# Cross-attention with layer norm, followed by top-3 routed two-layer expert feed-forward

A Trainium2 kernel in raw Bass, and a series of changes to it. Each change is traced through the code, then its result is given.

The kernel handles 16 tiles of 128 tokens in two phases: cross-attention against 64 keys per batch, then a feed-forward layer in which three routers weigh twelve experts. PE does the projections, transposes and expert products in eight PSUM banks. ACT copies high parts out of PSUM and applies exp and Gelu, while DVE does statistics, low parts, top-3 selection and the weighted sums. Pool prepares constants, inverse deviations, low weight parts and half of the block-diagonal keys, and SP streams the expert weights through a ring of three and stores the results. Each engine runs its own program, and counting semaphores such as `setup_dve`, `q_ready`, `route` and `acc` order every hand-over between engines.

## The inputs

The reference program's inputs, by name, type and shape:

~~~text
x: float32 [2, 1024, 256]
ctx_1024: float32 [2, 64, 256]
mask_BxSxS2_ik1: int32 [2, 1024, 64]
L0_xattn_Wq: float32 [256, 256]
L0_xattn_bq: float32 [256]
L0_xattn_Wk: float32 [256, 256]
L0_xattn_bk: float32 [256]
L0_xattn_Wv: float32 [256, 256]
L0_xattn_bv: float32 [256]
L0_xattn_Wo: float32 [256, 256]
L0_xattn_bo: float32 [256]
L0_ffn_P_w: float32 [64, 256]
L0_ffn_U1: float32 [12, 64]
L0_ffn_U2: float32 [12, 64]
L0_ffn_U3: float32 [12, 64]
L0_ffn_W1: float32 [12, 256, 256]
L0_ffn_W2: float32 [12, 256, 256]
L0_ffn_b2: float32 [12, 256]
~~~

## The kernel

This version passes the check below. Parts that the changes do not touch are left out, as marked.

~~~python
from contextlib import ExitStack
import concourse.bass as bass
from concourse import mybir
ALU = mybir.AluOpType
ACT = mybir.ActivationFunctionType
AX_X = mybir.AxisListType.X
F32 = mybir.dt.float32
F32R = mybir.dt.float32r
BF16 = mybir.dt.bfloat16
I32 = mybir.dt.int32
U32 = mybir.dt.uint32
P = 128
MASKED = -2.0 ** 99
LN_EPS = 1e-5
EULER = 2.718281828459045
TOP_K = 3
def xattn_ffn_kernel(nc: bass.Bass, x, mask, ctx_t, wq_t, bq, wk_t, bk, wv_t, bv, wo_t, bo,
                     p_w, u_t, w1_t, w2_t, b2, out):
    BATCH, SEQ, D = x.shape
    KEYS = mask.shape[2]
    HEADS = 16
    DK = D // HEADS
    C = D // P
    TPB = SEQ // P
    T = BATCH * TPB
    EXPERTS = w1_t.shape[1]
    PAIRS = EXPERTS // 2
    ROUTES = 3 * EXPERTS
    HPC = P // DK
    HP = HEADS // 2
    VW = DK + 1
    CHUNKS = 2 * PAIRS
    RING = 3
    SCALE = float(DK) ** -0.5
    assert 2 * KEYS == P and C == 2 and EXPERTS % 2 == 0 and CHUNKS == T - 4
    def later(t, n):
        return not isinstance(t, int) or t >= n
    def slot1(t):
        return 0 if isinstance(t, int) and t == 0 else 2 * t - 1
    def slot2(t):
        return 2 * T - 1 if isinstance(t, int) and t == T - 1 else 2 * t + 2
    KBD = 5 + 2 * C
    V_SET = KBD + 2 * BATCH
    SETUP = V_SET + 2
    FIRST = 2
    ROW = 32
    SUMS = EXPERTS + 1
    BANK = (0, 1, 2, 3, 4, 6)
    ROUTE_Z, ROUTE_TOP, ROUTE_EXP, ROUTE_INDEX, ROUTE_STEPS = 1, 4, 5, 8, 14
    with ExitStack() as ctx:
        def sb(name, shape, dt=F32):
            return ctx.enter_context(nc.sbuf_tensor(name, shape, dt))
        def sem(name):
            return ctx.enter_context(nc.semaphore(name))
# ... lines 55 to 132 left out
        banks = ctx.enter_context(nc.psum_tensor("banks", [P, 8, 512], F32))
        ps_s = banks[:, 0:2, :].rearrange("p b (h k) -> p (b h) k", k=KEYS)
        ps_pt = banks[:, 2:4, :].rearrange("p b n -> p (b n)").rearrange("p (j t) -> p j t", t=P)
        ps_v = banks[:, 4, 0:HP * 2 * VW]
        ps_x = banks[:, 5, 0:D].rearrange("p (c t) -> p c t", c=C)
        ps_a = banks[:, 6, 0:D].rearrange("p (c t) -> p c t", c=C)
        ps_o = banks[:, 6, 0:D]
        ps_q = banks[:, 7, 0:D].rearrange("p (c t) -> p c t", c=C)
        ps_o_last = banks[:, 7, P:P + D]
        ps_g = banks[:, 6, 0:C * ROUTES].rearrange("p (c r) -> p c r", c=C)
        ps_t = banks[:, 5, 0:D].rearrange("p (c t) -> p c t", c=C)
        ps_c3 = banks[0:3 * ROW, 7, 0:P]
        ps_y = banks[:, 7, P:P + D]
        ps_z = banks[:, 7, P + D:P + D + ROUTES]
        def is_last(t):
            return isinstance(t, int) and t == T - 1
        def h_buffers(t):
            return (xf_h, xf_l) if is_last(t) else (h_h, h_l)
        def weights2(t):
            return c_new if is_last(t) else c_cur
        x_in = [sem(f"x_in{i}") for i in range(3)]
        k_in, q_in, v_in, o_in, ffn_in = (sem(n) for n in ("k_in", "q_in", "v_in", "o_in", "ffn_in"))
        mask_in = [sem(f"mask_in{b}") for b in range(BATCH)]
        ctx_in, bq_in = sem("ctx_in"), sem("bq_in")
        w_in = [sem(f"w_in{r}") for r in range(RING)]
        bv_in, bo_in = sem("bv_in"), sem("bo_in")
        consts_set = sem("consts_set")
        setup_dve = sem("setup_dve")
        kt_done, v_done, g_done = sem("kt_done"), sem("v_done"), sem("g_done")
        ident_b_set, wo_hi, wo_lo = sem("ident_b_set"), sem("wo_hi"), sem("wo_lo")
        mask_set, kbd1_set, b2_hi = sem("mask_set"), sem("kbd1_set"), sem("b2_hi")
        w_hi = sem("w_hi")
        w_split = sem("w_split")
        var_ready, rstd_ready = sem("var_ready"), sem("rstd_ready")
        xb_ready = sem("xb_ready")
        bn_done, stats_ready, xn_ready = sem("bn_done"), sem("stats_ready"), sem("xn_ready")
        xt_done, xt_copied = sem("xt_done"), sem("xt_copied")
# ... lines 170 to 194 left out
        def _(sp):
            sp.dma_start(x_all[:, 0:FIRST, :], x_dram[0][:, 0:FIRST, :]).then_inc(x_in[0], 16)
            sp.dma_start(wk_sb[:, :, :], rows(wk_t)).then_inc(k_in, 16)
            sp.dma_start(wq_sb[:, :, :], rows(wq_t)).then_inc(q_in, 16)
            for b in range(BATCH):
                sp.dma_start(mask_all[:, b * TPB:(b + 1) * TPB, :], mask_dram[b]).then_inc(mask_in[b], 16)
            sp.dma_start(wv_sb[:, :, :], rows(wv_t)).then_inc(v_in, 16)
            sp.dma_start(x_all[:, FIRST:TPB, :], x_dram[0][:, FIRST:TPB, :]).then_inc(x_in[1], 16)
            sp.dma_start(wo_sb[:, :, :], rows(wo_t)).then_inc(o_in, 16)
            sp.dma_start(pw_sb[:, :], p_w).then_inc(ffn_in, 16)
            sp.dma_start(u_sb[:, :], u_t).then_inc(ffn_in, 16)
            for i in range(3):
                sp.dma_start(b2_sb[i * ROW:i * ROW + EXPERTS, :], b2).then_inc(ffn_in, 16)
            sp.dma_start(x_all[:, TPB:T, :], x_dram[1]).then_inc(x_in[2], 16)
            for n in range(CHUNKS):
                layer, pair = n // PAIRS, n % PAIRS
                if n >= RING:
                    sp.wait_ge(w_split, n - RING + 1)
                sp.dma_start(stage[:, n % RING, :, :],
                             w_dram[layer][:, :, pair * 2 * D:(pair + 1) * 2 * D]).then_inc(w_in[n % RING], 16)
            def store(b, j, sums):
                sp.wait_ge(acc, sums)
                sp.dma_start(out_dram[:, b, j, :], x_all[:, j + b * TPB, :]).then_inc(stored, 16)
            for b in range(BATCH):
                with sp.Fori(0, TPB if b < BATCH - 1 else TPB - 1) as j:
                    store(b, j, 2 * SUMS * j + (2 * SUMS * b * TPB + 3 * SUMS))
            store(BATCH - 1, TPB - 1, 2 * SUMS * T)
            sp.wait_ge(stored, 16 * T)
        @block.gpsimd
        def _(pool):
            pool.memset(ident[:, :], 0.0).then_inc(consts_set, 1)
            pool.memset(ones[:, :], 1.0).then_inc(consts_set, 1)
            pool.memset(head_of[:, :], 1.0).then_inc(consts_set, 1)
            pool.memset(minus_half[:, :], -0.5).then_inc(consts_set, 1)
            pool.memset(eps[:, :], LN_EPS).then_inc(consts_set, 1)
            pool.memset(euler[:, :], EULER).then_inc(consts_set, 1)
            pool.iota(iota_e[:, :], pattern=[[1, EXPERTS]], base=0, channel_multiplier=0,
                      allow_small_or_imprecise_dtypes=True).then_inc(consts_set, 1)
            pool.wait_ge(consts_set, 7)
            pool.affine_select(out=ident[:, :], in_=ident[:, :], compare_op=ALU.not_equal, fill=1.0, base=0,
                               pattern=[[-1, P]], channel_multiplier=1).then_inc(consts_set, 1)
            pool.affine_select(out=head_of[:, :], in_=head_of[:, :], compare_op=ALU.is_ge, fill=0.0, base=0,
                               pattern=[[-DK, HPC]], channel_multiplier=1).then_inc(consts_set, 1)
            pool.wait_ge(consts_set, 9)
            pool.affine_select(out=head_of[:, :], in_=head_of[:, :], compare_op=ALU.is_ge, fill=0.0, base=DK - 1,
                               pattern=[[DK, HPC]], channel_multiplier=-1).then_inc(consts_set, 1)
            pool.memset(b2_hhl[:, :].bitcast(F32), 0.0).then_inc(consts_set, 1)
            pool.memset(c3_hlh[:, :, :], 0.0).then_inc(consts_set, 1)
            pool.memset(v_ext[:, :, :, :], 0.0).then_inc(consts_set, 1)
            pool.wait_ge(consts_set, 13)
            for side in range(2):
                pool.memset(v_ext[side * KEYS:(side + 1) * KEYS, :, :, side * VW + DK], 1.0).then_inc(consts_set, 1)
            pool.wait_ge(consts_set, 15)
            def inverse_deviation(t, stats, var, out_sem):
                pool.wait_ge(stats, t + 1)
                pool.tensor_tensor(var_eps[:, :], mean_var[:, 1:2], eps[:, :], ALU.add).then_inc(var, 1)
                pool.wait_ge(var, t + 1)
                pool.tensor_tensor(rstd[:, :], var_eps[:, :], minus_half[:, :], ALU.pow).then_inc(out_sem, 1)
            def add_output_bias(t):
                pool.wait_ge(xn_ready, t + 1)
                pool.tensor_tensor(x_all[:, t, :], x_all[:, t, :], bo_sb[:, :], ALU.add).then_inc(xb_ready, 1)
            def split_weights(n, slot):
                pool.wait_ge(w_hi, n + 1)
                pool.tensor_tensor(w_l[:, n, :, :], stage[:, slot, :, :], w_h[:, n, :, :].bitcast(F32),
                                   ALU.subtract).then_inc(w_split, 1)
            def attention(t):
                inverse_deviation(t, stats_ready, var_ready, rstd_ready)
                add_output_bias(t - 1)
            def mask_keys(b):
                pool.wait_ge(mask_in[b], 16)
                pool.tensor_scalar(mask_bias[:, b * TPB:(b + 1) * TPB, :], mask_all[:, b * TPB:(b + 1) * TPB, :],
                                   0, MASKED, ALU.is_equal, ALU.mult).then_inc(mask_set, 1)
            def place_keys(c):
                for dst, src in ((kbd_h, kt_h), (kbd_l, kt_l)):
                    pool.tensor_tensor(dst[:, c, 1, :, :],
                                       src[:, c, KEYS:2 * KEYS].unsqueeze(1).to_broadcast([P, HPC, KEYS]),
                                       head_of[:, :].unsqueeze(2).to_broadcast([P, HPC, KEYS]),
                                       ALU.mult).then_inc(kbd1_set, 1)
            inverse_deviation(0, stats_ready, var_ready, rstd_ready)
            inverse_deviation(1, stats_ready, var_ready, rstd_ready)
            mask_keys(0)
            inverse_deviation(2, stats_ready, var_ready, rstd_ready)
            pool.wait_ge(bo_in, 16)
            add_output_bias(0)
            add_output_bias(1)
            pool.wait_ge(setup_dve, 5)
            place_keys(0)
            attention(3)
            place_keys(1)
            pool.wait_ge(wo_hi, 1)
            pool.tensor_tensor(wo_l[:, :, :], wo_sb[:, :, :], wo_h[:, :, :].bitcast(F32),
                               ALU.subtract).then_inc(wo_lo, 1)
            attention(4)
            mask_keys(1)
            with pool.Fori(0, CHUNKS // RING - 1) as g:
# ... lines 290 to 292 left out
            for n in range(CHUNKS - RING, CHUNKS):
                if n < CHUNKS - 1:
                    attention(n + 5)
                else:
                    add_output_bias(T - 1)
                    inverse_deviation(0, stats2_ready, var2_ready, rstd2_ready)
                split_weights(n, n % RING)
            def exponentials(t):
                pool.wait_ge(route, ROUTE_STEPS * t + ROUTE_EXP)
                pool.tensor_tensor(top_e[:, :], euler[:, :], top_d[:, :, :].rearrange("p r k -> p (r k)"),
                                   ALU.pow).then_inc(e_ready, 1)
            def split_c3(t):
                if is_last(t):
                    pool.wait_ge(route, ROUTE_STEPS * T)
                else:
                    pool.wait_ge(c_moved, t + 1)
                if later(t, 1):
                    pool.wait_ge(c3t_done, t)
                pool.tensor_tensor(c3_hlh[:, 0:3:2, 0:EXPERTS].bitcast(F32R),
                                   weights2(t)[:, 2:3, :].to_broadcast([P, 2, EXPERTS]),
                                   ones[:, 0:2 * EXPERTS].rearrange("p (k e) -> p k e", k=2),
                                   ALU.mult).then_inc(c3_hi, 1)
                pool.wait_ge(c3_hi, t + 1)
                pool.tensor_tensor(c3_hlh[:, 1, 0:EXPERTS], weights2(t)[:, 2, :], c3_hlh[:, 0, 0:EXPERTS],
                                   ALU.subtract).then_inc(c3_lo, 1)
            exponentials(0)
            inverse_deviation(1, stats2_ready, var2_ready, rstd2_ready)
            exponentials(1)
            split_c3(0)
            with pool.Fori(2, T) as t:
# ... lines 323 to 325 left out
            split_c3(T - 1)
        @block.scalar
        def _(act):
            act.dma_start(ctx_sb[:, :, :], rows(ctx_t)).then_inc(ctx_in, 16)
            act.dma_start(bk_sb[:, :], bk).then_inc(ctx_in, 16)
            act.dma_start(bq_sb[:, :], bq).then_inc(bq_in, 16)
            act.dma_start(bv_sb[:, :], bv.partition_broadcast(P)).then_inc(bv_in, 16)
            act.dma_start(bo_sb[:, :], bo.partition_broadcast(P)).then_inc(bo_in, 16)
            def copy_xt(t):
                act.wait_ge(xt_done, t + 1)
                if later(t, 1):
                    act.wait_ge(q_done, t)
                nc.scalar.activation(xn_t[:, :, :], ps_x, ACT.Copy).then_inc(xt_copied, 1)
            def q_high(t):
                act.wait_ge(q_done, t + 1)
                if later(t, 1):
                    act.wait_ge(s_done, t)
                for c in range(C):
                    nc.scalar.activation(q_h[:, c, :], ps_q[:, c, :], ACT.Identity,
                                         bias=bq_sb[:, c:c + 1]).then_inc(q_hi, 1)
            def exp_scores(t):
                act.wait_ge(s_ready, t + 1)
                if later(t, 1):
                    act.wait_ge(pt_done, 2 * t)
                nc.scalar.activation(prob[:, :, :], s_d[:, :, :], ACT.Exp).then_inc(p_ready, 1)
# ... lines 351 to 358 left out
            def a_high(t):
                act.wait_ge(at_done, t + 1)
                if later(t, 1):
                    act.wait_ge(o_done, t)
                nc.scalar.activation(a_h[:, :, :], ps_a, ACT.Copy).then_inc(a_hi, 1)
            def copy_xf(t):
# ... lines 365 to 370 left out
                nc.scalar.activation(xf_h[:, :, :], xf_t[:, :, :], ACT.Copy).then_inc(xf_hi, 1)
            act.wait_ge(consts_set, 8)
            nc.scalar.activation(ident_b[:, :], ident[:, :], ACT.Copy).then_inc(ident_b_set, 1)
            copy_xt(0)
# ... lines 375 to 382 left out
            act.wait_ge(ffn_in, 80)
            act.wait_ge(consts_set, 11)
            for i in range(3):
                r = slice(i * ROW, i * ROW + EXPERTS)
                nc.scalar.activation(b2_hhl[r, :], b2_sb[r, :], ACT.Copy).then_inc(b2_hi, 1)
            copy_pt(0)
            q_high(2)
            exp_scores(1)
            copy_xt(3)
            def attention(t):
                copy_pt(t)
                a_high(t - 1)
                q_high(t + 2)
                exp_scores(t + 1)
            def split_weights(g, r):
                act.wait_ge(w_in[r], g * 16 + 16)
                nc.scalar.activation(w_h[:, g * RING + r, :, :], stage[:, r, :, :], ACT.Copy).then_inc(w_hi, 1)
# ... lines 400 to 419 left out
            def h_high(t):
                act.wait_ge(ht_done, t + 1)
                nc.scalar.activation(h_buffers(t)[0][:, :, :], ps_t, ACT.Copy).then_inc(h_hi, 1)
            def copy_c3t(t):
                act.wait_ge(c3t_done, t + 1)
                nc.scalar.activation(c3_t[:, :], ps_c3, ACT.Copy).then_inc(c3t_copied, 1)
            def gelu(t, acc_count):
                act.wait_ge(acc, acc_count)
                if later(t, 1):
                    act.wait_ge(ht_done, t)
                nc.scalar.activation(h[:, :], h_in[:, :], ACT.Gelu).then_inc(h_ready, 1)
            gelu(0, SUMS)
            def experts(t):
                h_high(t)
                copy_c3t(t)
                gelu(t + 1, SUMS * 2 * (t + 1))
                copy_xf(t + 2)
# ... lines 437 to 445 left out
        def _(dve):
            def statistics(t, src, done, ready):
                dve.bn_stats(bn[:, :], src[:, t, :]).then_inc(done, 1)
                dve.wait_ge(done, t + 1)
                dve.memset(waited[:, :], 0.0)
                dve.bn_aggr(mean_var[:, :], bn[:, :]).then_inc(ready, 1)
            def normalise(t, src, dst, rstd_sem, ready):
                dve.wait_ge(rstd_sem, t + 1)
                dve.tensor_scalar(dst[:, :], src[:, t, :], mean_var[:, 0:1], rstd[:, 0:1],
                                  ALU.subtract, ALU.mult).then_inc(ready, 1)
            def stats1(t):
                statistics(t, x_all, bn_done, stats_ready)
            def normalise1(t):
                if later(t, 1):
                    dve.wait_ge(xt_done, t)
                normalise(t, x_all, xn, rstd_ready, xn_ready)
            def normalise2(t):
                dve.wait_ge(xft_done, t)
                normalise(t, x_all, xf, rstd2_ready, xf_ready)
            def q_low(t):
                dve.wait_ge(q_hi, C * t + C)
                if later(t, 1):
                    dve.wait_ge(s_done, t)
                for c in range(C):
                    ins = dve.scalar_tensor_tensor(out=q_l[:, c, :], in0=ps_q[:, c, :], scalar=bq_sb[:, c:c + 1],
                                                   in1=q_h[:, c, :].bitcast(F32), op0=ALU.add, op1=ALU.subtract)
                ins.then_inc(q_ready, 1)
            def max_scores(t):
                dve.wait_ge(s_done, t + 1)
                dve.tensor_reduce(s_max[:, :], ps_s, AX_X, ALU.max).then_inc(s_maxed, 1)
            def subtract_max(t):
                if later(t, 1):
                    dve.wait_ge(p_ready, t)
                dve.wait_ge(s_maxed, t + 1)
                dve.tensor_tensor(s_d[:, :, :], ps_s, s_max[:, :].unsqueeze(2).to_broadcast([P, HEADS, KEYS]),
                                  ALU.subtract).then_inc(s_ready, 1)
            def divide_by_sum(t):
# ... lines 483 to 488 left out
                dve.tensor_tensor(a_n[:, :].rearrange("p (h v) -> p h v", v=DK), pv[:, :, 0:DK],
                                  r_sum[:, :].unsqueeze(2).to_broadcast([P, HEADS, DK]),
                                  ALU.mult).then_inc(a_ready, 1)
            def a_low(t):
                dve.wait_ge(a_hi, t + 1)
                if later(t, 1):
                    dve.wait_ge(o_done, t)
                dve.tensor_tensor(a_l[:, :, :], ps_a, a_h[:, :, :].bitcast(F32), ALU.subtract).then_inc(a_lo, 1)
            def add_attention(t):
                dve.wait_ge(o_done, t + 1)
                dve.wait_ge(xb_ready, t + 1)
                o = ps_o_last if is_last(t) else ps_o
                dve.tensor_tensor(x_all[:, t, :], o, x_all[:, t, :], ALU.add).then_inc(x2_ready, 1)
            dve.wait_ge(x_in[0], 16)
            stats1(0)
            normalise1(0)
            stats1(1)
            dve.wait_ge(ctx_in, 32)
            dve.tensor_copy(ctx_dup[:, :, :, :, :],
                            ctx_sb[:, :, :].rearrange("p c (b k) -> p (c b) k", b=BATCH).unsqueeze(2)
                            .to_broadcast([P, C * BATCH, 2, KEYS])).then_inc(setup_dve, 1)
            dve.wait_ge(kt_done, 1)
            for c in range(C):
                dve.tensor_scalar(kt[:, c, :], banks[:, 0, c * P:(c + 1) * P], bk_sb[:, c:c + 1], SCALE,
                                  ALU.add, ALU.mult).then_inc(setup_dve, 1)
            dve.wait_ge(setup_dve, 3)
            dve.tensor_copy(kt_h[:, :, :].bitcast(F32R), kt[:, :, :]).then_inc(setup_dve, 1)
            dve.wait_ge(setup_dve, 4)
            dve.tensor_tensor(kt_l[:, :, :], kt[:, :, :], kt_h[:, :, :], ALU.subtract).then_inc(setup_dve, 1)
            normalise1(1)
            dve.wait_ge(setup_dve, 5)
            dve.wait_ge(consts_set, 10)
            for c in range(C):
                for dst, src in ((kbd_h, kt_h), (kbd_l, kt_l)):
                    dve.tensor_tensor(dst[:, c, 0, :, :],
                                      src[:, c, 0:KEYS].unsqueeze(1).to_broadcast([P, HPC, KEYS]),
                                      head_of[:, :].unsqueeze(2).to_broadcast([P, HPC, KEYS]),
                                      ALU.mult).then_inc(setup_dve, 1)
            q_low(0)
            dve.wait_ge(x_in[1], 16)
            stats1(2)
            dve.wait_ge(consts_set, 15)
            dve.wait_ge(bv_in, 16)
            dve.wait_ge(v_done, 1)
            for b in range(BATCH):
                for side in range(2):
                    r = slice(side * KEYS, (side + 1) * KEYS)
                    v = banks[r, 2 + b, 0:D].rearrange("p (j s v) -> p j s v", s=2, v=DK)[:, :, side, :]
                    bias = bv_sb[r, :].rearrange("p (j s v) -> p j s v", s=2, v=DK)[:, :, side, :]
                    dve.tensor_tensor(v_ext[r, b, :, side * VW:side * VW + DK], v, bias,
                                      ALU.add).then_inc(setup_dve, 1)
            normalise1(2)
            stats1(3)
            max_scores(0)
            subtract_max(0)
            q_low(1)
            max_scores(1)
            subtract_max(1)
            q_low(2)
            normalise1(3)
            dve.wait_ge(g_done, 1)
            dve.tensor_copy(g[:, :, :], ps_g).then_inc(setup_dve, 1)
            divide_by_sum(0)
            stats1(4)
            dve.wait_ge(b2_hi, 3)
            r = slice(2 * ROW, 2 * ROW + EXPERTS)
            dve.tensor_tensor(b2_hhl[r, :], b2_sb[r, :], b2_hhl[r, :].bitcast(F32),
                              ALU.subtract).then_inc(setup_dve, 1)
            def attention(t):
                max_scores(t + 1)
                subtract_max(t + 1)
                a_low(t - 1)
                q_low(t + 2)
                normalise1(t + 3)
                divide_by_sum(t)
                add_attention(t - 1)
# ... lines 565 to 570 left out
            attention(T - 4)
            def xf_low(t):
                dve.wait_ge(xf_hi, t + 1)
                dve.tensor_tensor(xf_l[:, :, :], xf_t[:, :, :], xf_h[:, :, :].bitcast(F32), ALU.subtract).then_inc(xf_lo, 1)
            def h_low(t):
                dve.wait_ge(h_hi, t + 1)
                high, low = h_buffers(t)
                dve.tensor_tensor(low[:, :, :], ps_t, high[:, :, :].bitcast(F32), ALU.subtract).then_inc(h_lo, 1)
            def find_top(t):
                n = ROUTE_STEPS * t
                dve.wait_ge(z_done, t + 1)
                dve.tensor_copy(z_sb[:, :, :].rearrange("p r e -> p (r e)"), ps_z).then_inc(route, 1)
                dve.wait_ge(route, n + ROUTE_Z)
                dve.memset(waited[:, :], 0.0)
                for r in range(3):
                    dve.max(top[:, r, :], z_sb[:, r, :]).then_inc(route, 1)
                dve.wait_ge(route, n + ROUTE_TOP)
                if later(t, 1):
                    dve.wait_ge(e_ready, t)
                dve.tensor_tensor(top_d[:, :, :], top[:, :, 0:TOP_K],
                                  top[:, :, 0:1].to_broadcast([P, 3, TOP_K]), ALU.subtract).then_inc(route, 1)
                for r in range(3):
                    dve.max_index(top_i[:, r, :], top[:, r, :], z_sb[:, r, :]).then_inc(route, 1)
            def combine_weights(t):
                n = ROUTE_STEPS * t + ROUTE_INDEX
                dve.wait_ge(route, n)
                dve.tensor_tensor(at_e[:, :, :, :],
                                  top_i[:, :, 0:TOP_K].unsqueeze(2).to_broadcast([P, 3, EXPERTS, TOP_K]),
                                  iota_e[:, :].unsqueeze(1).unsqueeze(3).to_broadcast([P, 3, EXPERTS, TOP_K]),
                                  ALU.is_equal).then_inc(route, 1)
                dve.wait_ge(e_ready, t + 1)
                e = top_e[:, :].rearrange("p (r k) -> p r k", r=3)
                dve.tensor_reduce(e_sum[:, :], e, AX_X, ALU.add).then_inc(route, 1)
                dve.wait_ge(route, n + 2)
                dve.reciprocal(e_rec[:, :], e_sum[:, :]).then_inc(route, 1)
                dve.wait_ge(route, n + 3)
                dve.tensor_tensor(top_w[:, :, :], e, e_rec[:, :].unsqueeze(2).to_broadcast([P, 3, TOP_K]),
                                  ALU.mult).then_inc(route, 1)
                dve.wait_ge(route, n + 4)
                dve.tensor_tensor(w_at_e[:, :, :, :], at_e[:, :, :, :],
                                  top_w[:, :, :].unsqueeze(2).to_broadcast([P, 3, EXPERTS, TOP_K]),
                                  ALU.mult).then_inc(route, 1)
                dve.wait_ge(route, n + 5)
                if later(t, 1):
                    dve.wait_ge(c_moved, t)
                dve.tensor_reduce(c_new[:, :, :], w_at_e[:, :, :, :], AX_X, ALU.add).then_inc(route, 1)
            def move_weights(t):
                dve.wait_ge(route, ROUTE_STEPS * (t + 1))
                if later(t, 1):
                    dve.wait_ge(c3t_done, t)
                    dve.wait_ge(acc, SUMS * (2 * t + 1))
                dve.tensor_copy(c_cur[:, :, :], c_new[:, :, :]).then_inc(c_moved, 1)
            def sum_pair(slot, pair, weights, sums, added):
                dve.wait_ge(pair_done, PAIRS * slot + pair + 1)
                for e in (2 * pair, 2 * pair + 1):
                    product = banks[:, BANK[pair], (e % 2) * D:(e % 2 + 1) * D]
                    if pair == 0 and e >= added:
                        dve.tensor_scalar(sums[e % 2][:, :], product, weights[:, e:e + 1], None,
                                          ALU.mult).then_inc(acc, 1)
                        continue
                    if pair > 0:
                        dve.wait_ge(acc, SUMS * slot + e - 1)
                    dve.scalar_tensor_tensor(out=sums[e % 2][:, :], in0=product, scalar=weights[:, e:e + 1],
                                             in1=sums[e % 2][:, :], op0=ALU.mult, op1=ALU.add).then_inc(acc, 1)
            def last_sum(slot, sums, dst):
                dve.wait_ge(acc, SUMS * slot + EXPERTS)
                dve.tensor_tensor(dst, sums[0][:, :], sums[1][:, :], ALU.add).then_inc(acc, 1)
            def layer1_pairs(t, pairs, last=True):
                for pair in pairs:
                    if pair == 0:
                        dve.wait_ge(route, ROUTE_STEPS * (t + 1))
                    if pair == 0 and later(t, 1):
                        dve.wait_ge(h_ready, t)
                    sum_pair(slot1(t), pair, c_new[:, 0, :], sum1, 0)
                    if pair == PAIRS - 1 and last:
                        last_sum(slot1(t), sum1, h_in[:, :])
            def start_layer2(t):
                dve.wait_ge(y_done, t + 1)
                if is_last(t):
                    dve.wait_ge(acc, SUMS * slot2(t))
                dve.tensor_tensor(sum2[0][:, :], ps_y, x_all[:, t, :], ALU.add).then_inc(y_added, 1)
                dve.wait_ge(y_added, t + 1)
                if not is_last(t):
                    dve.wait_ge(c_moved, t + 1)
            def layer2_pairs(t, pairs):
                for pair in pairs:
                    sum_pair(slot2(t), pair, weights2(t)[:, 1, :], sum2, 1)
                    if pair == PAIRS - 1:
                        last_sum(slot2(t), sum2, x_all[:, t, :])
# ... lines 660 to 676 left out
            normalise2(1)
            layer1_pairs(0, range(0, 2))
            a_low(T - 2)
            divide_by_sum(T - 1)
            add_attention(T - 2)
            layer1_pairs(0, range(2, 3))
            a_low(T - 1)
            layer1_pairs(0, range(3, PAIRS), last=False)
            add_attention(T - 1)
            xf_low(1)
            last_sum(0, sum1, h_in[:, :])
            find_top(1)
            move_weights(0)
            combine_weights(1)
            def experts(t, ahead=True):
                if ahead:
                    statistics(t + 2, x_all, bn2_done, stats2_ready)
                layer1_pairs(t + 1, range(0, 3))
                if ahead:
                    normalise2(t + 2)
                layer1_pairs(t + 1, range(3, 4))
                h_low(t)
                layer1_pairs(t + 1, range(4, PAIRS))
                start_layer2(t)
                layer2_pairs(t, range(0, 1))
                if ahead:
                    xf_low(t + 2)
                layer2_pairs(t, range(1, 4))
                if ahead:
                    find_top(t + 2)
                else:
                    h_low(t + 1)
                layer2_pairs(t, range(4, PAIRS))
                if ahead:
                    move_weights(t + 1)
                    combine_weights(t + 2)
            experts(0)
            with dve.Fori(1, T - 2) as t:
                experts(t)
            experts(T - 2, ahead=False)
            start_layer2(T - 1)
            layer2_pairs(T - 1, range(PAIRS))
        @block.tensor
        def _(pe):
            def split_product(dst, left, right):
                (lh, ll), (rh, rl) = left, right
                terms = [(c, a, b) for c in range(C) for a, b in ((lh, rh), (ll, rh), (lh, rl))]
                for i, (c, a, b) in enumerate(terms):
                    ins = pe.matmul(dst, a(c), b(c), start=(i == 0), stop=(i == len(terms) - 1))
                return ins
            def whole(w):
                return lambda c: w[:, c, :]
            def keys_project():
                pe.wait_ge(k_in, 16)
                pe.wait_ge(ctx_in, 32)
                for m in range(C):
                    for c in range(C):
                        ins = pe.matmul(banks[:, 0, m * P:(m + 1) * P], wk_sb[:, c, m * P:(m + 1) * P],
                                        ctx_sb[:, c, :], start=(c == 0), stop=(c == C - 1))
                ins.then_inc(kt_done, 1)
            def values_project():
                pe.wait_ge(v_in, 16)
                pe.wait_ge(setup_dve, 1)
                for b in range(BATCH):
                    for c in range(C):
                        ins = pe.matmul(banks[:, 2 + b, 0:D], ctx_dup[:, c, b, :, :].rearrange("p s k -> p (s k)"),
                                        wv_sb[:, c, :], start=(c == 0), stop=(c == C - 1))
                ins.then_inc(v_done, 1)
            def router_weights():
                pe.wait_ge(ffn_in, 80)
                for c in range(C):
                    ins = pe.matmul(ps_g[:, c, :], pw_sb[:, c * P:(c + 1) * P],
                                    u_sb[:, :], start=True, stop=True)
                ins.then_inc(g_done, 1)
            def transpose_x(t):
                pe.wait_ge(xn_ready, t + 1)
                if later(t, 1):
                    pe.wait_ge(xt_copied, t)
                for c in range(C):
                    ins = pe.transpose(ps_x[:, c, :], xn[:, c * P:(c + 1) * P], ident[:, :])
                ins.then_inc(xt_done, 1)
            def queries(t):
                pe.wait_ge(xt_copied, t + 1)
                if later(t, 1):
                    pe.wait_ge(q_ready, t)
                for m in range(C):
                    for c in range(C):
                        ins = pe.matmul(ps_q[:, m, :], wq_sb[:, c, m * P:(m + 1) * P], xn_t[:, c, :],
                                        start=(c == 0), stop=(c == C - 1))
                ins.then_inc(q_done, 1)
            def scores(t, b):
                pe.wait_ge(q_ready, t + 1)
                if later(t, 1):
                    pe.wait_ge(s_ready, t)
                for c in range(C):
                    kh = kbd_h[:, c, b, :, :].rearrange("p h k -> p (h k)")
                    kl = kbd_l[:, c, b, :, :].rearrange("p h k -> p (h k)")
                    pe.matmul(banks[:, c, :].rearrange("p (h k) -> p h k", k=KEYS), ident_b[:, :],
                              mask_bias[:, t, :].unsqueeze(1).to_broadcast([P, HPC, KEYS]), start=True, stop=False)
                    pe.matmul(banks[:, c, :], q_h[:, c, :], kh, start=False, stop=False)
                    pe.matmul(banks[:, c, :], q_l[:, c, :], kh, start=False, stop=False)
                    ins = pe.matmul(banks[:, c, :], q_h[:, c, :], kl, start=False, stop=True)
                ins.then_inc(s_done, 1)
            def transpose_probs(t):
                pe.wait_ge(p_ready, t + 1)
                if later(t, 1):
                    pe.wait_ge(pt_copied, 2 * t)
                for half in range(2):
                    for j in range(half * HP // 2, (half + 1) * HP // 2):
                        ins = pe.transpose(ps_pt[:, j, :], prob[:, 2 * j:2 * j + 2, :].rearrange("p h k -> p (h k)"),
                                           ident[:, :])
                    ins.then_inc(pt_done, 1)
            def weigh_values(t, b):
                if later(t, 1):
                    pe.wait_ge(a_ready, t)
                for half in range(2):
                    pe.wait_ge(pt_copied, 2 * t + half + 1)
                    for j in range(half * HP // 2, (half + 1) * HP // 2):
                        ins = pe.matmul(ps_v[:, j * 2 * VW:(j + 1) * 2 * VW], prob_t[:, j, :], v_ext[:, b, j, :],
                                        start=True, stop=True)
                ins.then_inc(pv_done, 1)
            def transpose_a(t):
                pe.wait_ge(a_ready, t + 1)
                if later(t, 1):
                    pe.wait_ge(x2_ready, t)
                for c in range(C):
                    ins = pe.transpose(ps_a[:, c, :], a_n[:, c * P:(c + 1) * P], ident[:, :])
                ins.then_inc(at_done, 1)
            def output_project(t):
                if isinstance(t, int) and t == 0:
                    pe.wait_ge(wo_lo, 1)
                pe.wait_ge(a_lo, t + 1)
                o = ps_o_last if is_last(t) else ps_o
                split_product(o, (whole(a_h), whole(a_l)), (whole(wo_h), whole(wo_l))).then_inc(o_done, 1)
            def transpose_xf(t):
                pe.wait_ge(xf_ready, t + 1)
                if later(t, 2):
                    pe.wait_ge(h_lo, t - 1)
                else:
                    pe.wait_ge(xf_copied if t else xt_copied, 1 if t else T)
                for c in range(C):
                    ins = pe.transpose(ps_t[:, c, :], xf[:, c * P:(c + 1) * P], ident[:, :])
                ins.then_inc(xft_done, 1)
# ... lines 820 to 835 left out
            def transpose_c3(t):
                pe.wait_ge(c3_lo, t + 1)
                if later(t, 1):
                    pe.wait_ge(y_added, t)
                pe.transpose(ps_c3, c3_hlh[:, :, :].rearrange("p k r -> p (k r)"), ident[:, :]).then_inc(c3t_done, 1)
            def expert_bias(t):
                pe.wait_ge(c3t_copied, t + 1)
                pe.matmul(ps_y, c3_t[:, :], b2_hhl[:, :], start=True, stop=True).then_inc(y_done, 1)
            def expert_pairs(slot, pairs, left, layer):
                for pair in pairs:
                    if later(slot, 1):
                        pe.wait_ge(acc, SUMS * slot - SUMS + 2 * pair + 2)
                    n = layer * PAIRS + pair
                    split_product(banks[:, BANK[pair], :], left,
                                  (lambda c: w_h[:, n, c, :], lambda c: w_l[:, n, c, :])).then_inc(pair_done, 1)
            xf_parts, h_parts = (whole(xf_h), whole(xf_l)), (whole(h_h), whole(h_l))
            pe.wait_ge(consts_set, 8)
            transpose_x(0)
            keys_project()
            pe.wait_ge(q_in, 16)
            queries(0)
            transpose_x(1)
            values_project()
            pe.wait_ge(setup_dve, KBD)
            pe.wait_ge(mask_set, 1)
            pe.wait_ge(ident_b_set, 1)
            scores(0, 0)
            queries(1)
            router_weights()
            transpose_x(2)
            scores(1, 0)
            pe.wait_ge(setup_dve, V_SET)
            transpose_probs(0)
            queries(2)
            weigh_values(0, 0)
            transpose_x(3)
            pe.wait_ge(setup_dve, V_SET + 1)
            def attention(t, b, b_next):
                scores(t + 1, b_next)
                transpose_probs(t)
                transpose_a(t - 1)
                queries(t + 2)
                weigh_values(t, b)
                output_project(t - 1)
            attention(1, 0, 0)
            transpose_x(4)
            pe.wait_ge(kbd1_set, 2 * C)
            pe.wait_ge(mask_set, BATCH)
            pe.wait_ge(setup_dve, SETUP)
            with pe.Fori(2, T - 3) as t:
                attention(t, t // TPB, (t + 1) // TPB)
                transpose_x(t + 3)
            attention(T - 3, BATCH - 1, BATCH - 1)
# ... lines 889 to 894 left out
            output_project(T - 3)
            pe.wait_ge(w_split, PAIRS)
            pe.wait_ge(s_ready, T)
            pe.wait_ge(xf_lo, 1)
# ... lines 899 to 912 left out
            def experts(t, ahead=True):
                pe.wait_ge(xf_lo, t + 2)
                expert_pairs(slot1(t + 1), range(0, 3), xf_parts, 0)
                transpose_h(t)
                transpose_c3(t)
                expert_pairs(slot1(t + 1), range(3, PAIRS), xf_parts, 0)
                expert_bias(t)
                pe.wait_ge(h_lo, t + 1)
                if ahead:
                    transpose_xf(t + 2)
                expert_pairs(slot2(t), range(0, 3), h_parts, 1)
                if ahead:
                    logits(t + 2)
                else:
                    transpose_h(t + 1)
                    transpose_c3(t + 1)
                expert_pairs(slot2(t), range(3, PAIRS), h_parts, 1)
# ... lines 930 to 936 left out
_INS = ["x", "mask", "ctx_t", "wq_t", "bq", "wk_t", "bk", "wv_t", "bv", "wo_t", "bo", "p_w", "u_t", "w1_t", "w2_t", "b2"]
_OUTS = [((2, 1024, 256), "float32")]
def kernel(x, ctx_1024, mask_BxSxS2_ik1, L0_xattn_Wq, L0_xattn_bq, L0_xattn_Wk, L0_xattn_bk, L0_xattn_Wv,
# ... lines 940 to 961 left out
    for name in _INS:
        a = _np.ascontiguousarray(laid_out[name])
        arrays[f"in_{name}_dram"] = a
        args.append(nc.dram_tensor(f"in_{name}_dram", a.shape, _mybir.dt.from_np(a.dtype), kind="ExternalInput").ap())
    for i, (shape, dtype) in enumerate(_OUTS):
        dt = _mybir.dt.from_np(_np.dtype(dtype))
        args.append(nc.dram_tensor(f"out_{i}_dram", shape, dt, kind="ExternalOutput").ap())
# ... lines 969 to 972 left out
~~~

## The check

Each version is built for the chip and then run in the instruction-level simulator with its race detector on. The run must end, and the outputs must be finite and agree with the reference within bounds. A version can fail by a data race (a PSUM bank conflict among them), a semaphore race, a deadlock, NaN or inf, wrong values, a read of memory that it has not written, or a refusal by the build. The simulator fills memory that was never written with NaN and refuses most reads of bytes that still belong to an earlier tile.

## Change 1, to the kernel above

~~~diff
--- before.py
+++ after.py
@@ -39,7 +39,7 @@
         return 0 if isinstance(t, int) and t == 0 else 2 * t - 1
     def slot2(t):
         return 2 * T - 1 if isinstance(t, int) and t == T - 1 else 2 * t + 2
-    KBD = 5 + 2 * C
+    KBD = 7
     V_SET = KBD + 2 * BATCH
     SETUP = V_SET + 2
     FIRST = 2
@@ -144,6 +144,12 @@
         ps_c3 = banks[0:3 * ROW, 7, 0:P]
         ps_y = banks[:, 7, P:P + D]
         ps_z = banks[:, 7, P + D:P + D + ROUTES]
+        def place_keys(engine, b, c, signal):
+            for dst, src in ((kbd_h, kt_h), (kbd_l, kt_l)):
+                engine.tensor_tensor(dst[:, c, b, :, :],
+                                     src[:, c, b * KEYS:(b + 1) * KEYS].unsqueeze(1).to_broadcast([P, HPC, KEYS]),
+                                     head_of[:, :].unsqueeze(2).to_broadcast([P, HPC, KEYS]),
+                                     ALU.mult).then_inc(signal, 1)
         def is_last(t):
             return isinstance(t, int) and t == T - 1
         def h_buffers(t):
@@ -160,7 +166,7 @@
         setup_dve = sem("setup_dve")
         kt_done, v_done, g_done = sem("kt_done"), sem("v_done"), sem("g_done")
         ident_b_set, wo_hi, wo_lo = sem("ident_b_set"), sem("wo_hi"), sem("wo_lo")
-        mask_set, kbd1_set, b2_hi = sem("mask_set"), sem("kbd1_set"), sem("b2_hi")
+        mask_set, kbd_pool, b2_hi = sem("mask_set"), sem("kbd_pool"), sem("b2_hi")
         w_hi = sem("w_hi")
         w_split = sem("w_split")
         var_ready, rstd_ready = sem("var_ready"), sem("rstd_ready")
@@ -199,6 +205,8 @@
             for b in range(BATCH):
                 sp.dma_start(mask_all[:, b * TPB:(b + 1) * TPB, :], mask_dram[b]).then_inc(mask_in[b], 16)
             sp.dma_start(wv_sb[:, :, :], rows(wv_t)).then_inc(v_in, 16)
+            sp.dma_start(bv_sb[:, :], bv.partition_broadcast(P)).then_inc(bv_in, 16)
+            sp.dma_start(bo_sb[:, :], bo.partition_broadcast(P)).then_inc(bo_in, 16)
             sp.dma_start(x_all[:, FIRST:TPB, :], x_dram[0][:, FIRST:TPB, :]).then_inc(x_in[1], 16)
             sp.dma_start(wo_sb[:, :, :], rows(wo_t)).then_inc(o_in, 16)
             sp.dma_start(pw_sb[:, :], p_w).then_inc(ffn_in, 16)
@@ -264,23 +272,18 @@
                 pool.wait_ge(mask_in[b], 16)
                 pool.tensor_scalar(mask_bias[:, b * TPB:(b + 1) * TPB, :], mask_all[:, b * TPB:(b + 1) * TPB, :],
                                    0, MASKED, ALU.is_equal, ALU.mult).then_inc(mask_set, 1)
-            def place_keys(c):
-                for dst, src in ((kbd_h, kt_h), (kbd_l, kt_l)):
-                    pool.tensor_tensor(dst[:, c, 1, :, :],
-                                       src[:, c, KEYS:2 * KEYS].unsqueeze(1).to_broadcast([P, HPC, KEYS]),
-                                       head_of[:, :].unsqueeze(2).to_broadcast([P, HPC, KEYS]),
-                                       ALU.mult).then_inc(kbd1_set, 1)
             inverse_deviation(0, stats_ready, var_ready, rstd_ready)
             inverse_deviation(1, stats_ready, var_ready, rstd_ready)
             mask_keys(0)
+            pool.wait_ge(setup_dve, 5)
+            place_keys(pool, 0, 1, kbd_pool)
             inverse_deviation(2, stats_ready, var_ready, rstd_ready)
             pool.wait_ge(bo_in, 16)
             add_output_bias(0)
             add_output_bias(1)
-            pool.wait_ge(setup_dve, 5)
-            place_keys(0)
+            place_keys(pool, 1, 0, kbd_pool)
             attention(3)
-            place_keys(1)
+            place_keys(pool, 1, 1, kbd_pool)
             pool.wait_ge(wo_hi, 1)
             pool.tensor_tensor(wo_l[:, :, :], wo_sb[:, :, :], wo_h[:, :, :].bitcast(F32),
                                ALU.subtract).then_inc(wo_lo, 1)
@@ -329,8 +332,6 @@
             act.dma_start(ctx_sb[:, :, :], rows(ctx_t)).then_inc(ctx_in, 16)
             act.dma_start(bk_sb[:, :], bk).then_inc(ctx_in, 16)
             act.dma_start(bq_sb[:, :], bq).then_inc(bq_in, 16)
-            act.dma_start(bv_sb[:, :], bv.partition_broadcast(P)).then_inc(bv_in, 16)
-            act.dma_start(bo_sb[:, :], bo.partition_broadcast(P)).then_inc(bo_in, 16)
             def copy_xt(t):
                 act.wait_ge(xt_done, t + 1)
                 if later(t, 1):
@@ -497,7 +498,7 @@
             def add_attention(t):
                 dve.wait_ge(o_done, t + 1)
                 dve.wait_ge(xb_ready, t + 1)
-                o = ps_o_last if is_last(t) else ps_o
+                o = ps_o_last if isinstance(t, int) and t == T - 1 else ps_o
                 dve.tensor_tensor(x_all[:, t, :], o, x_all[:, t, :], ALU.add).then_inc(x2_ready, 1)
             dve.wait_ge(x_in[0], 16)
             stats1(0)
@@ -527,7 +528,7 @@
             q_low(0)
             dve.wait_ge(x_in[1], 16)
             stats1(2)
-            dve.wait_ge(consts_set, 15)
+            dve.wait_ge(consts_set, 13)
             dve.wait_ge(bv_in, 16)
             dve.wait_ge(v_done, 1)
             for b in range(BATCH):
@@ -692,11 +693,10 @@
                 if ahead:
                     statistics(t + 2, x_all, bn2_done, stats2_ready)
                 layer1_pairs(t + 1, range(0, 3))
+                h_low(t)
                 if ahead:
                     normalise2(t + 2)
-                layer1_pairs(t + 1, range(3, 4))
-                h_low(t)
-                layer1_pairs(t + 1, range(4, PAIRS))
+                layer1_pairs(t + 1, range(3, PAIRS))
                 start_layer2(t)
                 layer2_pairs(t, range(0, 1))
                 if ahead:
@@ -850,13 +850,14 @@
                                   (lambda c: w_h[:, n, c, :], lambda c: w_l[:, n, c, :])).then_inc(pair_done, 1)
             xf_parts, h_parts = (whole(xf_h), whole(xf_l)), (whole(h_h), whole(h_l))
             pe.wait_ge(consts_set, 8)
+            keys_project()
             transpose_x(0)
-            keys_project()
             pe.wait_ge(q_in, 16)
             queries(0)
             transpose_x(1)
             values_project()
             pe.wait_ge(setup_dve, KBD)
+            pe.wait_ge(kbd_pool, 2)
             pe.wait_ge(mask_set, 1)
             pe.wait_ge(ident_b_set, 1)
             scores(0, 0)
@@ -879,7 +880,7 @@
                 output_project(t - 1)
             attention(1, 0, 0)
             transpose_x(4)
-            pe.wait_ge(kbd1_set, 2 * C)
+            pe.wait_ge(kbd_pool, 6)
             pe.wait_ge(mask_set, BATCH)
             pe.wait_ge(setup_dve, SETUP)
             with pe.Fori(2, T - 3) as t:
~~~

The change moves `place_keys` into a shared helper, adds a third Pool call of it, sets `KBD` to 7, moves two bias loads to another queue, lowers a `consts_set` wait to 13 and reorders `h_low` and `keys_project`. Two things are to be checked: whether `KBD`, `V_SET` and `SETUP` match the increments DVE makes on `setup_dve`, and whether each block of `kbd_h` and `kbd_l` has one writer or ordered writers.

DVE still runs `for c in range(C):` over its key products. `setup_dve` is therefore 5 after `kt_l`, 9 after four products, 13 after four `v_ext` writes, 14 after `g` and 15 after `b2_hhl`. The constants are now 7, 11 and 13, each two short. `pe.wait_ge(setup_dve, SETUP)` passes at the last `v_ext` write, without covering `g` and `b2_hhl`.

The helper's signature is `place_keys(engine, b, c, signal)`, so `place_keys(pool, 0, 1, kbd_pool)` writes `kbd_h[:, 1, 0]`. DVE's loop at c = 1 writes that block too. Pool writes behind `setup_dve` 5. DVE writes behind its own 5, `consts_set` 10 and `rstd_ready` 2, and Pool raises the last in `inverse_deviation(1)`, before `mask_keys(0)` and the key products. DVE waits for no `kbd_pool`.

The two writes of `kbd_h[:, 1, 0]` are unordered. Since `head_of` holds zeros and ones, both products have the same values, but that gives them no order. This fault precedes the short counts, because DVE's products come before `q_low(0)`, whose `q_ready` gates `scores(0, 0)`.

Verdict: it fails with a data race.

Result: the version failed with a data race.

~~~text
RaceCondition: Single-core race (core 0)
WRITE(kbd_h) without proper synchronization with prior op WRITE(kbd_h) which is Pool instruction #26, but this WRITE is only synchronized with Pool instructions through #24.
Prior Instruction I-172 :  PL TensorTensor wait:S[setup_dve]>=5 out=[dt.float32r@kbd_h_set+1024:[[2048, 128], [1, 512]]] in=[dt.float32@kt_h_set+128:[[256, 128], [0, 8], [1, 64]], dt.float32@head_of_set:[[8, 128], [1, 8], [0, 64]]] op=AluOpType.mult  update:S[kbd_pool]++1
Current Instruction I-723 : DVE TensorTensor out=[dt.float32r@kbd_h_set+1024:[[2048, 128], [1, 512]]] in=[dt.float32@kt_h_set+128:[[256, 128], [0, 8], [1, 64]], dt.float32@head_of_set:[[8, 128], [1, 8], [0, 64]]] op=AluOpType.mult  update:S[setup_dve]++1
~~~

## Change 2, to the kernel above

~~~diff
--- before.py
+++ after.py
@@ -302,18 +302,15 @@
                 pool.tensor_tensor(top_e[:, :], euler[:, :], top_d[:, :, :].rearrange("p r k -> p (r k)"),
                                    ALU.pow).then_inc(e_ready, 1)
             def split_c3(t):
-                if is_last(t):
-                    pool.wait_ge(route, ROUTE_STEPS * T)
-                else:
-                    pool.wait_ge(c_moved, t + 1)
+                pool.wait_ge(c_moved, t + 1)
                 if later(t, 1):
                     pool.wait_ge(c3t_done, t)
                 pool.tensor_tensor(c3_hlh[:, 0:3:2, 0:EXPERTS].bitcast(F32R),
-                                   weights2(t)[:, 2:3, :].to_broadcast([P, 2, EXPERTS]),
+                                   c_cur[:, 2:3, :].to_broadcast([P, 2, EXPERTS]),
                                    ones[:, 0:2 * EXPERTS].rearrange("p (k e) -> p k e", k=2),
                                    ALU.mult).then_inc(c3_hi, 1)
                 pool.wait_ge(c3_hi, t + 1)
-                pool.tensor_tensor(c3_hlh[:, 1, 0:EXPERTS], weights2(t)[:, 2, :], c3_hlh[:, 0, 0:EXPERTS],
+                pool.tensor_tensor(c3_hlh[:, 1, 0:EXPERTS], c_cur[:, 2, :], c3_hlh[:, 0, 0:EXPERTS],
                                    ALU.subtract).then_inc(c3_lo, 1)
             exponentials(0)
             inverse_deviation(1, stats2_ready, var2_ready, rstd2_ready)
~~~

The change makes `split_c3` wait on `c_moved` and read `c_cur` for every tile, where the last tile used `route` and `c_new`. Two things are to be checked: whether `c_moved` reaches the count that `split_c3(T - 1)` waits for, and whether `c_cur` holds the last tile's weights when `split_c3(T - 1)` reads it.

`c_moved` is raised once per `move_weights` call. DVE calls `move_weights(0)`, then `move_weights(t + 1)` in `experts(t)` under `if ahead:`. `experts(0)` and the 13 trips of `dve.Fori(1, T - 2)` cover tiles 1 to 14, and `experts(T - 2, ahead=False)` skips the call. The total is 15, while `split_c3(T - 1)` now waits for 16.

`c_cur` is last written for tile 14. Tile 15's weights stay in `c_new`, so the new source would also hold the wrong tile's weights. That read is never reached, because the wait stands in front of it.

With Pool parked, `c3_lo` stays at 15. PE, in `experts(T - 2, ahead=False)`, reaches `transpose_c3(t + 1)`, which wants 16, after pairs 0 to 2 of slot 30: `pair_done` is 6 * 30 + 3 = 183. DVE's `sum_pair` for pair 3 wants 184. Pool waits for DVE, DVE for PE and PE for Pool. ACT's `copy_c3t(15)` wants the transpose PE has not issued, so nothing moves again.

Verdict: it deadlocks.

Result: the version deadlocked.

~~~text
DeadlockException: Deadlock detected!
simulate(): machine quiescent with 6 timeline(s) still parked — deadlock:
  The program has branches, so an instruction said to be still to come may never run.
  Core 0: PL is stuck at I-353 (EventSemaphore, just before kernel.py:308): c_moved (Sem167) is 15 and must be >= 16. Everything found on this core that adds to it has run; DVE I-1365 (TensorCopy, kernel.py:619) is the last in program order.
  Core 0: DVE is stuck at I-1443 (EventSemaphore, just before kernel.py:630): pair_done (Sem174) is 183 and must be >= 184. PE I-2323 (Matmult, kernel.py:722) would add 1, but comes 7 instructions after I-2315, where PE is stuck; 8 more instructions would add to it.
[cut]
~~~

## Change 3, to the kernel above

~~~diff
--- before.py
+++ after.py
@@ -39,7 +39,7 @@
         return 0 if isinstance(t, int) and t == 0 else 2 * t - 1
     def slot2(t):
         return 2 * T - 1 if isinstance(t, int) and t == T - 1 else 2 * t + 2
-    KBD = 5 + 2 * C
+    KBD = 7
     V_SET = KBD + 2 * BATCH
     SETUP = V_SET + 2
     FIRST = 2
@@ -144,6 +144,12 @@
         ps_c3 = banks[0:3 * ROW, 7, 0:P]
         ps_y = banks[:, 7, P:P + D]
         ps_z = banks[:, 7, P + D:P + D + ROUTES]
+        def place_keys(engine, b, c, signal):
+            for dst, src in ((kbd_h, kt_h), (kbd_l, kt_l)):
+                engine.tensor_tensor(dst[:, c, b, :, :],
+                                     src[:, c, b * KEYS:(b + 1) * KEYS].unsqueeze(1).to_broadcast([P, HPC, KEYS]),
+                                     head_of[:, :].unsqueeze(2).to_broadcast([P, HPC, KEYS]),
+                                     ALU.mult).then_inc(signal, 1)
         def is_last(t):
             return isinstance(t, int) and t == T - 1
         def h_buffers(t):
@@ -160,7 +166,7 @@
         setup_dve = sem("setup_dve")
         kt_done, v_done, g_done = sem("kt_done"), sem("v_done"), sem("g_done")
         ident_b_set, wo_hi, wo_lo = sem("ident_b_set"), sem("wo_hi"), sem("wo_lo")
-        mask_set, kbd1_set, b2_hi = sem("mask_set"), sem("kbd1_set"), sem("b2_hi")
+        mask_set, kbd_pool, b2_hi = sem("mask_set"), sem("kbd_pool"), sem("b2_hi")
         w_hi = sem("w_hi")
         w_split = sem("w_split")
         var_ready, rstd_ready = sem("var_ready"), sem("rstd_ready")
@@ -199,6 +205,8 @@
             for b in range(BATCH):
                 sp.dma_start(mask_all[:, b * TPB:(b + 1) * TPB, :], mask_dram[b]).then_inc(mask_in[b], 16)
             sp.dma_start(wv_sb[:, :, :], rows(wv_t)).then_inc(v_in, 16)
+            sp.dma_start(bv_sb[:, :], bv.partition_broadcast(P)).then_inc(bv_in, 16)
+            sp.dma_start(bo_sb[:, :], bo.partition_broadcast(P)).then_inc(bo_in, 16)
             sp.dma_start(x_all[:, FIRST:TPB, :], x_dram[0][:, FIRST:TPB, :]).then_inc(x_in[1], 16)
             sp.dma_start(wo_sb[:, :, :], rows(wo_t)).then_inc(o_in, 16)
             sp.dma_start(pw_sb[:, :], p_w).then_inc(ffn_in, 16)
@@ -264,23 +272,18 @@
                 pool.wait_ge(mask_in[b], 16)
                 pool.tensor_scalar(mask_bias[:, b * TPB:(b + 1) * TPB, :], mask_all[:, b * TPB:(b + 1) * TPB, :],
                                    0, MASKED, ALU.is_equal, ALU.mult).then_inc(mask_set, 1)
-            def place_keys(c):
-                for dst, src in ((kbd_h, kt_h), (kbd_l, kt_l)):
-                    pool.tensor_tensor(dst[:, c, 1, :, :],
-                                       src[:, c, KEYS:2 * KEYS].unsqueeze(1).to_broadcast([P, HPC, KEYS]),
-                                       head_of[:, :].unsqueeze(2).to_broadcast([P, HPC, KEYS]),
-                                       ALU.mult).then_inc(kbd1_set, 1)
             inverse_deviation(0, stats_ready, var_ready, rstd_ready)
             inverse_deviation(1, stats_ready, var_ready, rstd_ready)
             mask_keys(0)
+            pool.wait_ge(setup_dve, 5)
+            place_keys(pool, 0, 1, kbd_pool)
             inverse_deviation(2, stats_ready, var_ready, rstd_ready)
             pool.wait_ge(bo_in, 16)
             add_output_bias(0)
             add_output_bias(1)
-            pool.wait_ge(setup_dve, 5)
-            place_keys(0)
+            place_keys(pool, 1, 0, kbd_pool)
             attention(3)
-            place_keys(1)
+            place_keys(pool, 1, 1, kbd_pool)
             pool.wait_ge(wo_hi, 1)
             pool.tensor_tensor(wo_l[:, :, :], wo_sb[:, :, :], wo_h[:, :, :].bitcast(F32),
                                ALU.subtract).then_inc(wo_lo, 1)
@@ -329,8 +332,6 @@
             act.dma_start(ctx_sb[:, :, :], rows(ctx_t)).then_inc(ctx_in, 16)
             act.dma_start(bk_sb[:, :], bk).then_inc(ctx_in, 16)
             act.dma_start(bq_sb[:, :], bq).then_inc(bq_in, 16)
-            act.dma_start(bv_sb[:, :], bv.partition_broadcast(P)).then_inc(bv_in, 16)
-            act.dma_start(bo_sb[:, :], bo.partition_broadcast(P)).then_inc(bo_in, 16)
             def copy_xt(t):
                 act.wait_ge(xt_done, t + 1)
                 if later(t, 1):
@@ -518,12 +519,7 @@
             normalise1(1)
             dve.wait_ge(setup_dve, 5)
             dve.wait_ge(consts_set, 10)
-            for c in range(C):
-                for dst, src in ((kbd_h, kt_h), (kbd_l, kt_l)):
-                    dve.tensor_tensor(dst[:, c, 0, :, :],
-                                      src[:, c, 0:KEYS].unsqueeze(1).to_broadcast([P, HPC, KEYS]),
-                                      head_of[:, :].unsqueeze(2).to_broadcast([P, HPC, KEYS]),
-                                      ALU.mult).then_inc(setup_dve, 1)
+            place_keys(dve, 0, 0, setup_dve)
             q_low(0)
             dve.wait_ge(x_in[1], 16)
             stats1(2)
@@ -692,11 +688,10 @@
                 if ahead:
                     statistics(t + 2, x_all, bn2_done, stats2_ready)
                 layer1_pairs(t + 1, range(0, 3))
+                h_low(t)
                 if ahead:
                     normalise2(t + 2)
-                layer1_pairs(t + 1, range(3, 4))
-                h_low(t)
-                layer1_pairs(t + 1, range(4, PAIRS))
+                layer1_pairs(t + 1, range(3, PAIRS))
                 start_layer2(t)
                 layer2_pairs(t, range(0, 1))
                 if ahead:
@@ -850,13 +845,14 @@
                                   (lambda c: w_h[:, n, c, :], lambda c: w_l[:, n, c, :])).then_inc(pair_done, 1)
             xf_parts, h_parts = (whole(xf_h), whole(xf_l)), (whole(h_h), whole(h_l))
             pe.wait_ge(consts_set, 8)
+            keys_project()
             transpose_x(0)
-            keys_project()
             pe.wait_ge(q_in, 16)
             queries(0)
             transpose_x(1)
             values_project()
             pe.wait_ge(setup_dve, KBD)
+            pe.wait_ge(kbd_pool, 2)
             pe.wait_ge(mask_set, 1)
             pe.wait_ge(ident_b_set, 1)
             scores(0, 0)
@@ -879,7 +875,7 @@
                 output_project(t - 1)
             attention(1, 0, 0)
             transpose_x(4)
-            pe.wait_ge(kbd1_set, 2 * C)
+            pe.wait_ge(kbd_pool, 6)
             pe.wait_ge(mask_set, BATCH)
             pe.wait_ge(setup_dve, SETUP)
             with pe.Fori(2, T - 3) as t:
~~~

The change divides key placement between DVE and Pool through a shared `place_keys`, renumbers `KBD`, moves two bias loads to another queue, and reorders `keys_project` and `h_low`. Two things are to be checked: whether the waits before `scores(0, 0)` cover every `kbd_h` and `kbd_l` block it reads, and whether `V_SET` and `SETUP` match the increments DVE makes on `setup_dve`.

In `place_keys(engine, b, c, signal)` the batch comes before the chunk. `place_keys(dve, 0, 0, setup_dve)` fills chunk 0 of batch 0 in `kbd_h` and `kbd_l`, raising `setup_dve` from 5 to 7. `place_keys(pool, 0, 1, kbd_pool)` fills chunk 1 and raises `kbd_pool` to 2. `scores(0, 0)` reads exactly these four blocks, behind `pe.wait_ge(setup_dve, KBD)` and `pe.wait_ge(kbd_pool, 2)`. Batch 1 brings `kbd_pool` to 6, awaited before the PE loop, whose first batch 1 read is tile 8. Pool's wait for `setup_dve` 5 closes no circle: on the way to 5 DVE needs `rstd_ready` 1, already given, and `keys_project`, which stands behind loads and `consts_set` 8, also given earlier.

From 7, four `v_ext` writes give 11, which is `V_SET`. The copy of `g` gives 12, which is `V_SET + 1`, and `b2_hhl` gives 13, which is `SETUP`.

The two bias loads precede SP's first wait. `h_low(t)` now follows the sums of pairs 0 to 2, and PE issues `transpose_h(t)` right behind those pairs.

Verdict: it passes the check.

Result: the version passed the check.

## Change 4, on top of change 3

~~~diff
--- before.py
+++ after.py
@@ -709,6 +709,7 @@
             with dve.Fori(1, T - 2) as t:
                 experts(t)
             experts(T - 2, ahead=False)
+            h_low(T - 1)
             start_layer2(T - 1)
             layer2_pairs(T - 1, range(PAIRS))
         @block.tensor
@@ -798,10 +799,8 @@
                     ins = pe.transpose(ps_a[:, c, :], a_n[:, c * P:(c + 1) * P], ident[:, :])
                 ins.then_inc(at_done, 1)
             def output_project(t):
-                if isinstance(t, int) and t == 0:
-                    pe.wait_ge(wo_lo, 1)
                 pe.wait_ge(a_lo, t + 1)
-                o = ps_o_last if is_last(t) else ps_o
+                o = ps_o_last if isinstance(t, int) and t == T - 1 else ps_o
                 split_product(o, (whole(a_h), whole(a_l)), (whole(wo_h), whole(wo_l))).then_inc(o_done, 1)
             def transpose_xf(t):
                 pe.wait_ge(xf_ready, t + 1)
@@ -845,14 +844,13 @@
                                   (lambda c: w_h[:, n, c, :], lambda c: w_l[:, n, c, :])).then_inc(pair_done, 1)
             xf_parts, h_parts = (whole(xf_h), whole(xf_l)), (whole(h_h), whole(h_l))
             pe.wait_ge(consts_set, 8)
+            transpose_x(0)
             keys_project()
-            transpose_x(0)
             pe.wait_ge(q_in, 16)
             queries(0)
             transpose_x(1)
             values_project()
             pe.wait_ge(setup_dve, KBD)
-            pe.wait_ge(kbd_pool, 2)
             pe.wait_ge(mask_set, 1)
             pe.wait_ge(ident_b_set, 1)
             scores(0, 0)
~~~

The change adds an `h_low(T - 1)` call after the last `experts`, removes the PE waits on `wo_lo` and on `kbd_pool` at 2, and puts `transpose_x(0)` before `keys_project`. Two things are to be checked: whether Pool's writes of `kbd_h`, `kbd_l` and `wo_l` are ordered before PE reads them, and whether every `h_low(T - 1)` write of `xf_l` is ordered against PE's reads.

`place_keys(pool, 0, 1, kbd_pool)` writes `kbd_h[:, 1, 0]`, since b = 0 and c = 1. Ahead of `scores(0, 0)` PE now waits for `setup_dve` 7, which covers DVE's chunk 0, and for `mask_set` 1. `mask_keys(0)` gives that signal, and Pool issues it before the key products. `q_ready` leads back through DVE to `rstd_ready` 2, earlier still. The Trainium skill, "Trainium Architecture — The Big Picture", states that engines run in parallel and synchronize only through semaphores. At c = 1, `scores(0, 0)` reads `kbd_h[:, 1, 0]` with no order after Pool's write.

`wo_l` has the same gap. `output_project(0)` waits only for `a_lo` 1, and Pool writes `wo_l` after `place_keys(pool, 1, 1, kbd_pool)`. That read belongs to `attention(1, 0, 0)`, so it comes later than the key read.

`experts(T - 2, ahead=False)` already calls `h_low(t + 1)`. The added call rewrites `xf_l` on an `h_hi` count already met and waits for no PE read, but it stands near the end of DVE's program. The unordered read in `scores(0, 0)` is met first.

Verdict: it fails with a data race.

Result: the version failed with a data race.

~~~text
RaceCondition: Single-core race (core 0)
READ(kbd_h) without proper synchronization with prior op WRITE(kbd_h) which is Pool instruction #26, but this READ is only synchronized with Pool instructions through #25.
Prior Instruction I-172 :  PL TensorTensor wait:S[setup_dve]>=5 out=[dt.float32r@kbd_h_set+1024:[[2048, 128], [1, 512]]] in=[dt.float32@kt_h_set+128:[[256, 128], [0, 8], [1, 64]], dt.float32@head_of_set:[[8, 128], [1, 8], [0, 64]]] op=AluOpType.mult  update:S[kbd_pool]++1
Current Instruction I-1534 :  PE Matmult out=[dt.float32@banks_set+512:[[4096, 128], [1, 512]]] in=[dt.float32r@kbd_h_set+1024:[[2048, 128], [1, 512]], dt.float32r@q_h_set+128:[[256, 128], [1, 128]]] start_tensor_calc=False stop_tensor_calc=False tile_size=(128, 128) tile_position=(0, 0) 
~~~
